# Gated cross-attention plus top-2 mixture-of-experts layer in hand-synchronised engine programs: first full version

A Trainium2 kernel in raw Bass, reviewed for correctness before it was run.

## The reference

~~~python
import numpy as np
import jax
import jax.numpy as jnp
def _softmax(x, axis=-1):
    return jax.nn.softmax(x, axis=axis)
def _gelu(x):
    return jax.nn.gelu(x, approximate=True)
def _silu(x):
    return jax.nn.silu(x)
def _sigmoid(x):
    return jax.nn.sigmoid(x)
def _layernorm(x, axis=-1, eps=1e-05):
    m = jnp.mean(x, axis=axis, keepdims=True)
    v = jnp.var(x, axis=axis, keepdims=True)
    return (x - m) / jnp.sqrt(v + eps)
def _scatter_add(tgt, idx, src, axis=0):
    return tgt.at[idx].add(src)
def _segment_sum(src, seg, n):
    return jax.ops.segment_sum(src, seg, n)
kernel_name = 'mk_flamingo_gated_d1_seqx_r4_699739'
def setup_inputs(seed: int=0):
    np.random.seed(seed)
    _w = jnp.asarray
    def _rec_inputs():
        import jax
        import jax.numpy as jnp
        _rk = jax.random.key(seed)
        x = 0.5 + 0.2887 * jax.random.normal(jax.random.fold_in(_rk, 1), (4, 512, 512), jnp.float32)
        _lenS = 512 - jax.random.randint(jax.random.fold_in(_rk, 7), (4,), 0, max(1, 512 // 4) + 1, jnp.int32)
        _lenS2 = 512 - jax.random.randint(jax.random.fold_in(_rk, 8), (4,), 0, max(1, 512 // 4) + 1, jnp.int32)
        _ctx_512P = jax.random.normal(jax.random.fold_in(_rk, 11), (4, 16, 128), jnp.float32)
        _ctx_512c = jax.random.dirichlet(jax.random.fold_in(_rk, 511), 0.3 * jnp.ones((16,), jnp.float32), (4, 512))
        _ctx_512t = jnp.einsum('bsk,bkd->bsd', _ctx_512c, _ctx_512P)
        _ctx_512t = _ctx_512t * jax.lax.rsqrt(jnp.mean(jnp.square(_ctx_512t)) + 1e-12) * 0.953939
        ctx_512 = 7.22013e-05 + 1.00017 * (_ctx_512t + 0.3 * jax.random.normal(jax.random.fold_in(_rk, 611), (4, 512, 128), jnp.float32))
        _validS = jnp.arange(512)[None, :] < _lenS[:, None]
        _validS2 = jnp.arange(512)[None, :] < _lenS2[:, None]
        _causal = jnp.tril(jnp.ones((512, 512), dtype=bool))
        mask_SxS2_bk1 = jnp.broadcast_to(_validS2[0:1, :], (512, 512))
        mask_BxS2_bf0 = jnp.logical_not(jnp.ones((4, 512), dtype=bool))
        _g = jax.random.normal(jax.random.fold_in(_rk, 9001), (2, 1), jnp.float32)
        _g = jnp.sign(_g) * jnp.maximum(jnp.abs(_g), 1.0) + (_g == 0) * 1.0
        g_xattn = _g[0]
        g_ffn = _g[1]
        return (x, ctx_512, mask_SxS2_bk1, mask_BxS2_bf0, g_xattn, g_ffn)
    x, ctx_512, mask_SxS2_bk1, mask_BxS2_bf0, g_xattn, g_ffn = _rec_inputs()
    def _L0_xattn_setup():
        import jax, jax.numpy as jnp
        import numpy as np
        B, S, H = (8, 512, 128)
        key = jax.random.key(seed)
        kq, kk, kqc, kwq, kwk = jax.random.split(key, 5)
        q = jax.random.normal(kq, (B, S, H), dtype=jnp.float32)
        k = jax.random.normal(kk, (B, S, H), dtype=jnp.float32)
        qc_score = jax.random.uniform(kqc, (B, S, S), dtype=jnp.float32)
        attn_mask = jnp.triu(jnp.ones((S, S), dtype=bool), k=1)
        key_padding_mask = jnp.zeros((B, S), dtype=bool)
        scale = 1.0 / np.sqrt(H)
        Wq = jax.random.normal(kwq, (H, H), dtype=jnp.float32) * scale
        Wk = jax.random.normal(kwk, (H, H), dtype=jnp.float32) * scale
        bq = jnp.zeros((H,), dtype=jnp.float32)
        bk = jnp.zeros((H,), dtype=jnp.float32)
        return {'q': q, 'k': k, 'attn_mask': attn_mask, 'key_padding_mask': key_padding_mask, 'qc_score': qc_score, 'Wq': Wq, 'bq': bq, 'Wk': Wk, 'bk': bk}
    _L0_xattn_all = _L0_xattn_setup()
    _L0_xattn_in = {k: v for k, v in _L0_xattn_all.items() if k in ('Wq', 'bq', 'Wk', 'bk')}
    del _L0_xattn_all
    def _L0_ffn_setup():
        import jax, jax.numpy as jnp
        import numpy as np
        B, S, D = (4, 512, 512)
        E, K, M = (8, 2, 256)
        key = jax.random.key(seed)
        k0, k1, k2, k3, k4 = jax.random.split(key, 5)
        d_scale = D ** (-0.5)
        m_scale = M ** (-0.5)
        return {'x': jax.random.normal(k0, (B, S, D), jnp.float32), 'w_gate': jax.random.normal(k1, (D, E), jnp.float32) * d_scale, 'wi_0': jax.random.normal(k2, (E, D, M), jnp.float32) * d_scale, 'wi_1': jax.random.normal(k3, (E, D, M), jnp.float32) * d_scale, 'wo': jax.random.normal(k4, (E, M, D), jnp.float32) * m_scale}
    _L0_ffn_all = _L0_ffn_setup()
    _L0_ffn_in = {k: v for k, v in _L0_ffn_all.items() if k in ('w_gate', 'wi_0', 'wi_1', 'wo')}
    del _L0_ffn_all
    return {'x': x, 'ctx_512': ctx_512, 'mask_SxS2_bk1': mask_SxS2_bk1, 'mask_BxS2_bf0': mask_BxS2_bf0, 'g_xattn': g_xattn, 'g_ffn': g_ffn, 'L0_xattn_Wq': _L0_xattn_in['Wq'], 'L0_xattn_bq': _L0_xattn_in['bq'], 'L0_xattn_Wk': _L0_xattn_in['Wk'], 'L0_xattn_bk': _L0_xattn_in['bk'], 'L0_ffn_w_gate': _L0_ffn_in['w_gate'], 'L0_ffn_wi_0': _L0_ffn_in['wi_0'], 'L0_ffn_wi_1': _L0_ffn_in['wi_1'], 'L0_ffn_wo': _L0_ffn_in['wo']}
def reference(x, ctx_512, mask_SxS2_bk1, mask_BxS2_bf0, g_xattn, g_ffn, L0_xattn_Wq, L0_xattn_bq, L0_xattn_Wk, L0_xattn_bk, L0_ffn_w_gate, L0_ffn_wi_0, L0_ffn_wi_1, L0_ffn_wo):
    import jax
    import jax.numpy as jnp
    def _L0_xattn_ref(q, k, attn_mask, key_padding_mask, qc_score, Wq, bq, Wk, bk):
        import jax, jax.numpy as jnp
        import numpy as np
        B, S, H = (8, 512, 128)
        qp = jnp.einsum('bsh,oh->bso', q, Wq) + bq
        kp = jnp.einsum('bth,oh->bto', k, Wk) + bk
        scaling = jnp.asarray(float(H) ** (-0.5), dtype=qp.dtype)
        scores = jnp.einsum('bsh,bth->bst', qp, kp) * scaling
        scores = scores * qc_score
        mask = attn_mask[None, :, :] | key_padding_mask[:, None, :]
        scores = jnp.where(mask, -jnp.inf, scores)
        return jax.nn.softmax(scores, axis=-1)
    def _L0_ffn_ref(x, w_gate, wi_0, wi_1, wo):
        import jax, jax.numpy as jnp
        import numpy as np
        B, S, D = (4, 512, 512)
        E, K, M = (8, 2, 256)
        b, s, d = x.shape
        e = w_gate.shape[1]
        xf = x.reshape(-1, d)
        logits = jnp.dot(xf, w_gate)
        top_logits, top_idx = jax.lax.top_k(logits, K)
        weights = jax.nn.softmax(top_logits, axis=-1)
        flat_idx = top_idx.reshape(-1)
        sort_order = jnp.argsort(flat_idx)
        token_ids = sort_order // K
        sorted_x = jnp.take(xf, token_ids, axis=0)
        group_sizes = jnp.bincount(flat_idx, length=E).astype(jnp.int32)
        h0 = jax.lax.ragged_dot(sorted_x, wi_0, group_sizes)
        h1 = jax.lax.ragged_dot(sorted_x, wi_1, group_sizes)
        inter = jax.nn.silu(h0) * h1
        out_sorted = jax.lax.ragged_dot(inter, wo, group_sizes)
        unsort = jnp.argsort(sort_order)
        out = jnp.take(out_sorted, unsort, axis=0).reshape(-1, K, d)
        out = jnp.einsum('tkd,tk->td', out, weights)
        return out.reshape(b, s, d)
    x = x + jnp.tanh(g_xattn[0]) * _L0_xattn_ref(ctx_512, ctx_512, mask_SxS2_bk1, mask_BxS2_bf0, _layernorm(x, axis=-1), L0_xattn_Wq, L0_xattn_bq, L0_xattn_Wk, L0_xattn_bk)
    x = x + jnp.tanh(g_ffn[0]) * _L0_ffn_ref(_layernorm(x, axis=-1), L0_ffn_w_gate, L0_ffn_wi_0, L0_ffn_wi_1, L0_ffn_wo)
    return x
_drawn_inputs = setup_inputs
def setup_inputs(seed=0):
    import zlib
    import numpy as np
    out = dict(_drawn_inputs(seed))
    spreads = {'L0_xattn_bq': (0.0, 0.1), 'L0_xattn_bk': (0.0, 0.359)}
    factors = {}
    for name, (base, spread) in spreads.items():
        noise = np.random.default_rng([zlib.crc32(name.encode()), seed]).standard_normal(out[name].shape)
        drawn = base * np.exp(spread * noise) if base else spread * noise
        out[name] = jnp.asarray(drawn.astype(out[name].dtype))
    for name, factor in factors.items():
        out[name] = (out[name] * factor).astype(out[name].dtype)
    return out
~~~

## The kernel

A first version; none has passed the check yet.

The kernel computes a gated block of masked attention modulated by a layer norm, then a top-2 expert FFN, with five engine programs tied together by explicit semaphores. Batches are double-buffered through projection, scores, softmax, residual, second norm and routing. Normed rows and per-expert weights go to a DRAM table. One-hot matmuls then sort the token-expert pairs into 39 expert-aligned tiles of 128 rows, which are gathered, run through the selected expert's weights, and scatter-added onto the residual already stored in the output.

~~~python
from contextlib import ExitStack
import concourse.bass as bass
from concourse import mybir
F32 = mybir.dt.float32
BF16 = mybir.dt.bfloat16
I32 = mybir.dt.int32
U8 = mybir.dt.uint8
ALU = mybir.AluOpType
ACT = mybir.ActivationFunctionType
AX_X = mybir.AxisListType.X
P = 128
MASKED = -1e30
ALL_MASKED = -5e29
FAR = 65536.0
EPS = 1e-5
TOP_K = 2
ROW_BUFS = 4
def dims(x, ctx, w_gate, wi_0):
    B, S, D = x.shape
    E, M = w_gate.shape[1], wi_0.shape[2]
    tokens = B * S
    return dict(
        B=B, S=S, D=D, H=ctx.shape[2], E=E, M=M, tokens=tokens, KT=S // P, NT=tokens // P,
        DC=D // P, MC=M // P, ROW=D + E,
        TILES=(TOP_K * tokens + E * (P - 1)) // P,
    )
def gated_attention_moe(nc, x, ctx_in, mask_st, mask_bt, g_attn, g_ffn, wq, bq, wk, bk,
                        w_gate, wi_0, wi_1, wo, out, rows):
    n = dims(x, ctx_in, w_gate, wi_0)
    B, S, D, H, E, M = (n[k] for k in ("B", "S", "D", "H", "E", "M"))
    tokens, KT, NT, DC, MC, ROW, TILES = (n[k] for k in ("tokens", "KT", "NT", "DC", "MC", "ROW", "TILES"))
    scale = float(H) ** -0.5
    PAIRS = TOP_K * NT
    LOOPS = (TILES - 3) // ROW_BUFS
    assert H == P and D == 512 and M == 256 and 1 + LOOPS * ROW_BUFS + 2 == TILES
    with ExitStack() as ctx:
        def sb(name, shape, dt=F32):
            return ctx.enter_context(nc.sbuf_tensor(name, shape, dt))
        def sem(name):
            return ctx.enter_context(nc.semaphore(name))
        bank = [ctx.enter_context(nc.psum_tensor(f"bank{i}", [P, 512], F32)) for i in range(8)]
        ident = sb("ident", [P, P])
        upper = sb("upper", [P, P], BF16)
        ones = sb("ones", [P, P], BF16)
        lane_row = sb("lane_row", [P, P])
        tile_row = sb("tile_row", [P, TILES])
        expert_m = sb("expert_m", [P, E])
        step_row = sb("step_row", [P, NT])
        token_rel = sb("token_rel", [P, TOP_K, NT])
        pad_row = sb("pad_row", [P, 1])
        zero_rows = sb("zero_rows", [P, ROW])
        eps_col = sb("eps_col", [P, 1])
        wqk = sb("wqk", [P, 2, P])
        wqkT = sb("wqkT", [P, 2, P])
        bqk = sb("bqk", [P, 2])
        gates = sb("gates", [P, 2])
        tgates = sb("tgates", [P, 2])
        wg_sb = sb("wg_sb", [P, DC, E])
        wi_sb = sb("wi_sb", [P, E, DC, 2 * M])
        wo_sb = sb("wo_sb", [P, E, MC, D])
        m8 = sb("m8", [P, KT, S], U8)
        kp8 = sb("kp8", [P, B, S], U8)
        mask_s = sb("mask_s", [P, KT, S])
        mask_b = sb("mask_b", [P, 2, S])
        mask_f = sb("mask_f", [P, 4, S])
        x_sb = sb("x_sb", [P, 2, KT, S])
        c_sb = sb("c_sb", [P, 2, KT, P])
        cT = sb("cT", [P, S])
        qkT = sb("qkT", [P, 2, 2, S])
        prob = sb("prob", [P, 2, KT, S])
        xn = sb("xn", [P, 2, KT, D])
        xnT = sb("xnT", [P, 2, DC, P])
        stats = sb("stats", [P, 2, KT, 6])
        mv = sb("mv", [P, 2, 2, KT, 2])
        lnv = sb("lnv", [P, 2, KT])
        rstd0 = sb("rstd0", [P, 2, KT])
        tmp = sb("tmp", [P, 2, KT])
        rstd = sb("rstd", [P, 2, 2, KT])
        shift = sb("shift", [P, 2, KT])
        smax = sb("smax", [P, 2, KT])
        esc = sb("esc", [P, 2, KT])
        ebi = sb("ebi", [P, 2, KT])
        esum = sb("esum", [P, 2, KT])
        live = sb("live", [P, KT])
        coef = sb("coef", [P, KT])
        logit = sb("logit", [P, KT, E])
        cand = sb("cand", [P, KT, E])
        eq = sb("eq", [P, KT, E])
        best = sb("best", [P, 2, KT])
        which = sb("which", [P, KT])
        gap = sb("gap", [P, KT])
        egap = sb("egap", [P, KT])
        share = sb("share", [P, 2, KT])
        wtok = sb("wtok", [P, 2, KT, E])
        chose = sb("chose", [P, TOP_K, NT, E])
        chosen = sb("chosen", [P, E, NT], BF16)
        total = sb("total", [P, E, NT])
        incl = sb("incl", [P, E * NT])
        count = sb("count", [P, E])
        cmp_c = sb("cmp_c", [P, E, NT])
        ntile = sb("ntile", [P, E])
        tend = sb("tend", [P, E])
        adj = sb("adj", [P, E])
        place = sb("place", [P, E, NT])
        pick = sb("pick", [P, TOP_K, NT, E])
        pos = sb("pos", [P, PAIRS])
        pos_i = sb("pos_i", [P, PAIRS], I32)
        hi_i = sb("hi_i", [P, PAIRS], I32)
        hi = sb("hi", [P, PAIRS])
        lo = sb("lo", [P, PAIRS])
        val = sb("val", [P, PAIRS])
        at_lane = sb("at_lane", [P, 4, P])
        at_tile = sb("at_tile", [P, 4, TILES])
        slot_row = sb("slot_row", [P, TILES], I32)
        cmp_t = sb("cmp_t", [P, TILES, E])
        eid = sb("eid", [P, TILES])
        eid_i = sb("eid_i", [P, TILES], I32)
        is_exp = sb("is_exp", [P, TILES, E])
        gidx = sb("gidx", [P, ROW_BUFS], I32)
        sidx = sb("sidx", [P, 2], I32)
        xg = xn[:, :, :, :].rearrange("p a k d -> p (a k d)")[:, 0:ROW_BUFS * ROW]\
            .rearrange("p (q n) -> p q n", q=ROW_BUFS)
        old_prob = prob[:, :, :, :].rearrange("p a k d -> p (a k d)")
        def reuse(start, width):
            return old_prob[:, start:start + 2 * width].rearrange("p (a n) -> p a n", a=2)
        xgT = reuse(0, D)
        y_sb = reuse(2 * D, D)
        gate = reuse(4 * D, M)
        inter = reuse(4 * D + 2 * M, M)
        interT = reuse(4 * D + 4 * M, M)
        wdump = sb("wdump", [P, 2, E])
        wslot = sb("wslot", [P, 2])
        ps_score = bank[0:3]
        ps_logit = bank[3]
        ps_cT = bank[4]
        ps_q, ps_k = bank[5], bank[4]
        ps_xT = bank[6:8]
        ps_within, ps_total, ps_slot = bank[0], bank[1], bank[2]
        ps_h, ps_gT, ps_iT, ps_y = bank[0:2], bank[2:4], bank[4:6], bank[6:8]
        s_w = sem("small_weights_loaded")
        s_mask = sem("masks_loaded")
        s_x = [sem(f"x_loaded_{b}") for b in range(B)]
        s_c = [sem(f"ctx_loaded_{b}") for b in range(B)]
        s_big = sem("expert_weights_loaded")
        s_const = sem("constants_made")
        s_pool = sem("pool_step")
        s_tg = sem("gates_squashed")
        s_wT = sem("wqk_transposed")
        s_wTc = sem("wqk_copied")
        s_cT = sem("ctx_transposed")
        s_cTc = sem("ctx_copied")
        s_q = sem("q_projected")
        s_k = sem("k_projected")
        s_qc = sem("q_biased")
        s_kc = sem("k_biased")
        s_sc = sem("scores_made")
        s_t1 = sem("scores_taken")
        s_mf = sem("mask_tile_made")
        s_t2 = sem("mask_tile_used")
        s_dve = sem("dve_step")
        s_var = sem("variance_ready")
        s_r0 = sem("rstd_guess")
        s_act = sem("act_step")
        s_aff = sem("exp_operands_ready")
        s_e = sem("exp_done")
        s_x1 = sem("x1_done")
        s_sh = sem("norm_operands_ready")
        s_xn = sem("xn_done")
        s_xT = sem("xn_transposed")
        s_xTc = sem("xnT_copied")
        s_lg = sem("logits_made")
        s_lgc = sem("logits_taken")
        s_gap = sem("gap_ready")
        s_egap = sem("gap_exp")
        s_wt = sem("token_weights_ready")
        s_x1st = sem("x1_stored")
        s_xnst = [sem(f"xn_stored_{i}") for i in range(2)]
        s_wst = sem("token_weights_stored")
        s_zst = sem("padding_stored")
        s_ch = sem("chosen_ready")
        s_rank = sem("ranks_made")
        s_oh = sem("pair_onehots")
        s_sl = sem("pair_summed")
        s_slot = sem("slot_rows_ready")
        s_eid = sem("tile_experts_ready")
        s_g = [sem(f"rows_gathered_{i}") for i in range(ROW_BUFS)]
        s_gT = sem("rows_transposed")
        s_gTc = sem("rowsT_copied")
        s_h = sem("hidden_made")
        s_gate = sem("gate_done")
        s_ws = sem("slot_weight_ready")
        s_in = sem("inter_done")
        s_iT = sem("inter_transposed")
        s_iTc = sem("interT_copied")
        s_y = sem("y_made")
        s_yc = sem("y_copied")
        s_sct = sem("y_scattered")
        s_gi = sem("gather_index_ready")
        s_si = sem("scatter_index_ready")
        block = ctx.enter_context(nc.Block())
        out_v = out[0:tokens, :].rearrange("(b k p) d -> b p k d", b=B, p=P)
        xn_v = rows[0:tokens, 0:D].rearrange("(b k p) d -> b p k d", b=B, p=P)
        wt_v = rows[0:tokens, D:ROW].rearrange("(b k p) d -> b p k d", b=B, p=P)
        @block.sync
        def _(sp):
            sp.dma_start(wqk[:, 0, :], wq).then_inc(s_w, 16)
            sp.dma_start(wqk[:, 1, :], wk).then_inc(s_w, 16)
            sp.dma_start(bqk[:, 0:1], bq.rearrange("(o a) -> o a", a=1)).then_inc(s_w, 16)
            sp.dma_start(bqk[:, 1:2], bk.rearrange("(o a) -> o a", a=1)).then_inc(s_w, 16)
            sp.dma_start(gates[:, 0:1], g_attn.partition_broadcast(P)).then_inc(s_w, 16)
            sp.dma_start(gates[:, 1:2], g_ffn.partition_broadcast(P)).then_inc(s_w, 16)
            def load_batch(b):
                if b >= 2:
                    sp.wait_ge(s_cT, b - 1)
                sp.dma_start(c_sb[:, b % 2], ctx_in[b].rearrange("(k p) h -> p k h", p=P)).then_inc(s_c[b], 16)
                if b >= 2:
                    sp.wait_ge(s_x1st, 16 * (b - 1))
                    sp.wait_ge(s_xn, KT * (b - 1))
                sp.dma_start(x_sb[:, b % 2], x[b].rearrange("(k p) d -> p k d", p=P)).then_inc(s_x[b], 16)
            load_batch(0)
            sp.dma_start(m8[:, :, :], mask_st.rearrange("(k p) t -> p k t", p=P)).then_inc(s_mask, 16)
            sp.dma_start(kp8[:, :, :], mask_bt.partition_broadcast(P)).then_inc(s_mask, 16)
            sp.dma_start(wg_sb[:, :, :], w_gate.rearrange("(c p) e -> p c e", p=P)).then_inc(s_w, 16)
            load_batch(1)
            def load_expert(e):
                sp.dma_start(wi_sb[:, e, :, 0:M], wi_0[e].rearrange("(c p) m -> p c m", p=P)).then_inc(s_big, 16)
                sp.dma_start(wi_sb[:, e, :, M:2 * M], wi_1[e].rearrange("(c p) m -> p c m", p=P)).then_inc(s_big, 16)
                sp.dma_start(wo_sb[:, e, :, :], wo[e].rearrange("(c p) d -> p c d", p=P)).then_inc(s_big, 16)
            for e in range(0, 2):
                load_expert(e)
            load_batch(2)
            for e in range(2, 4):
                load_expert(e)
            load_batch(3)
            for e in range(4, E):
                load_expert(e)
        @block.gpsimd
        def _(pool):
            step = [0]
            def link(ins):
                step[0] += 1
                ins.then_inc(s_pool, 1)
                pool.wait_ge(s_pool, step[0])
            link(pool.memset(ident[:, :], 0.0))
            pool.affine_select(out=ident[:, :], in_=ident[:, :], compare_op=ALU.not_equal, fill=1.0, base=0,
                               pattern=[[-1, P]], channel_multiplier=1).then_inc(s_const, 1)
            pool.memset(eps_col[:, :], EPS).then_inc(s_const, 1)
            pool.wait_ge(s_mask, 32)
            link(pool.tensor_scalar(mask_s[:, :, :], m8[:, :, :], MASKED, None, ALU.mult))
            for b in range(B):
                if b >= 2:
                    pool.wait_ge(s_mf, KT * (b - 1))
                link(pool.tensor_scalar(mask_b[:, b % 2, :], kp8[:, b, :], MASKED, None, ALU.mult))
                for k in range(KT):
                    i = b * KT + k
                    if i >= 4:
                        pool.wait_ge(s_t2, i - 3)
                    pool.tensor_tensor(mask_f[:, i % 4, :], mask_s[:, k, :], mask_b[:, b % 2, :],
                                       ALU.add).then_inc(s_mf, 1)
                if b == 0:
                    pool.iota(expert_m[:, :], [[1, E]], base=-E, channel_multiplier=0,
                              allow_small_or_imprecise_dtypes=True).then_inc(s_const, 1)
                    link(pool.memset(upper[:, :], 1.0))
                    link(pool.affine_select(out=upper[:, :], in_=upper[:, :], compare_op=ALU.is_gt, fill=0.0,
                                            base=0, pattern=[[1, P]], channel_multiplier=-1))
                    pool.memset(ones[:, :], 1.0)
                    for t, pattern, base, mult in (
                        (lane_row, [[1, P]], 0, 0), (tile_row, [[1, TILES]], 0, 0), (step_row, [[P, NT]], 0, 0),
                        (token_rel, [[0, TOP_K], [P, NT]], -tokens, 1), (pad_row, [[0, 1]], tokens, 1),
                    ):
                        pool.iota(t[:], pattern, base=base, channel_multiplier=mult,
                                  allow_small_or_imprecise_dtypes=True)
                    link(pool.memset(zero_rows[:, :], 0.0))
                    pool.dma_start(rows[tokens:tokens + P, :], zero_rows[:, :]).then_inc(s_zst, 16)
                    pool.dma_start(out[tokens:tokens + P, :], zero_rows[:, 0:D]).then_inc(s_zst, 16)
                    pool.memset(pos_i[:, :], 0).then_inc(s_const, 1)
            pool.wait_ge(s_slot, 1)
            pool.wait_ge(s_zst, 32)
            for i in range(2):
                pool.wait_ge(s_xnst[i], 16 * (B // 2))
            pool.wait_ge(s_wst, 16 * B)
            pool.wait_ge(s_x1st, 16 * B)
            tally = pool.alloc_register("waits_passed")
            pool.reg_mov(tally, 0)
            def waited():
                pool.reg_add(tally, tally, 1)
            def gather(kk, r):
                q = r % ROW_BUFS
                pool.tensor_copy(gidx[:, q:q + 1], slot_row[:, bass.ds(ROW_BUFS * kk + r, 1)]).then_inc(s_gi, 1)
                pool.wait_ge(s_gi, ROW_BUFS * kk + r + 1)
                waited()
                pool.indirect_dma_start(xg[:, q, :], None, rows,
                                        bass.IndirectOffsetOnAxis(ap=gidx[:, q:q + 1], axis=0)).then_inc(s_g[q], 16)
            def scatter(kk, r):
                q = r % 2
                pool.tensor_copy(sidx[:, q:q + 1], slot_row[:, bass.ds(ROW_BUFS * kk + r, 1)]).then_inc(s_si, 1)
                pool.wait_ge(s_si, ROW_BUFS * kk + r + 1)
                pool.wait_ge(s_yc, ROW_BUFS * kk + r + 1)
                waited()
                pool.indirect_dma_start(out, bass.IndirectOffsetOnAxis(ap=sidx[:, q:q + 1], axis=0), y_sb[:, q, :],
                                        None, compute_op=ALU.add).then_inc(s_sct, 16)
                pool.wait_ge(s_sct, 16 * (ROW_BUFS * kk + r + 1))
            for r in range(ROW_BUFS):
                gather(0, r)
            turns = (TILES - ROW_BUFS) // ROW_BUFS
            with pool.Fori(0, turns) as kk:
                for r in range(ROW_BUFS):
                    scatter(kk, r)
                    gather(kk, r + ROW_BUFS)
            for j in range(turns * ROW_BUFS, TILES):
                scatter(0, j)
                if j + ROW_BUFS < TILES:
                    gather(0, j + ROW_BUFS)
        @block.scalar
        def _(act):
            step = [0]
            def link(ins):
                step[0] += 1
                ins.then_inc(s_act, 1)
                act.wait_ge(s_act, step[0])
            act.wait_ge(s_w, 16 * 7)
            act.activation(tgates[:, :], gates[:, :], ACT.Tanh).then_inc(s_tg, 1)
            act.wait_ge(s_const, 2)
            def guess(norm, b, nth):
                act.wait_ge(s_var, nth)
                link(act.activation(lnv[:, norm, :], mv[:, norm, b % 2, :, 1], ACT.Ln, bias=eps_col[:, 0:1]))
                act.activation(rstd0[:, norm, :], lnv[:, norm, :], ACT.Exp, scale=-0.5).then_inc(s_r0, 1)
            def project_out(b):
                act.wait_ge(s_cT, b + 1)
                if b >= 1:
                    act.wait_ge(s_k, b)
                act.activation(cT[:, :], ps_cT[:, :], ACT.Copy).then_inc(s_cTc, 1)
                if b >= 2:
                    act.wait_ge(s_sc, KT * (b - 1))
                act.wait_ge(s_q, b + 1)
                act.activation(qkT[:, b % 2, 0, :], ps_q[:, :], ACT.Identity, bias=bqk[:, 0:1]).then_inc(s_qc, 1)
                act.wait_ge(s_k, b + 1)
                act.activation(qkT[:, b % 2, 1, :], ps_k[:, :], ACT.Identity, bias=bqk[:, 1:2]).then_inc(s_kc, 1)
            def exps(b):
                for k in range(KT):
                    act.wait_ge(s_aff, KT * b + k + 1)
                    act.activation(prob[:, b % 2, k, :], prob[:, b % 2, k, :], ACT.Exp, scale=esc[:, b % 2, k:k + 1],
                                   bias=ebi[:, b % 2, k:k + 1], accum_out=esum[:, b % 2, k:k + 1]).then_inc(s_e, 1)
            def norm_out(b):
                act.wait_ge(s_x1, KT * (b + 1))
                act.dma_start(out_v[b], x_sb[:, b % 2]).then_inc(s_x1st, 16)
                act.wait_ge(s_sh, b + 1)
                for k in range(KT):
                    if b >= 2 and k == 0:
                        act.wait_ge(s_xnst[b % 2], 16 * (b // 2))
                        act.wait_ge(s_xT, KT * (b - 1))
                    act.activation(xn[:, b % 2, k, :], x_sb[:, b % 2, k, :], ACT.Identity,
                                   scale=rstd[:, 1, b % 2, k:k + 1], bias=shift[:, b % 2, k:k + 1]).then_inc(s_xn, 1)
                for k in range(KT):
                    i = KT * b + k
                    act.wait_ge(s_xT, i + 1)
                    if i >= 2:
                        act.wait_ge(s_lg, i - 1)
                    act.activation(xnT[:, i % 2].rearrange("p c t -> p (c t)"), ps_xT[i % 2][:, :],
                                   ACT.Copy).then_inc(s_xTc, 1)
                    if k == 0:
                        act.wait_ge(s_xn, KT * (b + 1))
                        act.dma_start(xn_v[b], xn[:, b % 2]).then_inc(s_xnst[b % 2], 16)
            def top2_exp(b):
                act.wait_ge(s_gap, b + 1)
                act.activation(egap[:, :], gap[:, :], ACT.Exp).then_inc(s_egap, 1)
                act.wait_ge(s_wt, b + 1)
                act.dma_start(wt_v[b], wtok[:, b % 2]).then_inc(s_wst, 16)
            guess(0, 0, 1)
            project_out(0)
            for b in range(B):
                if b + 1 < B:
                    guess(0, b + 1, 2 * b + 2)
                exps(b)
                if b + 1 < B:
                    project_out(b + 1)
                guess(1, b, 2 * b + 2 + (b + 1 < B))
                norm_out(b)
                top2_exp(b)
            def rows_out(kk, r):
                j = ROW_BUFS * kk + r
                act.wait_ge(s_gT, j + 1)
                if r >= 2:
                    act.wait_ge(s_h, j - 1)
                act.activation(xgT[:, r % 2, :], ps_gT[r % 2][:, :], ACT.Copy).then_inc(s_gTc, 1)
            def silu(kk, r):
                j = ROW_BUFS * kk + r
                act.wait_ge(s_h, j + 1)
                if r >= 2:
                    act.wait_ge(s_in, j - 1)
                act.activation(gate[:, r % 2, :], ps_h[r % 2][:, 0:M], ACT.Silu).then_inc(s_gate, 1)
            rows_out(0, 0)
            rows_out(0, 1)
            silu(0, 0)
            silu(0, 1)
            with act.Fori(0, LOOPS) as kk:
                for r in range(2, 2 + ROW_BUFS):
                    rows_out(kk, r)
                    silu(kk, r)
            rows_out(0, TILES - 1)
            silu(0, TILES - 1)
        @block.tensor
        def _(pe):
            pe.wait_ge(s_w, 16 * 7)
            pe.wait_ge(s_const, 1)
            for i in range(2):
                last = pe.transpose(ps_xT[0][:, i * P:(i + 1) * P], wqk[:, i, :], ident[:, :])
            last.then_inc(s_wT, 1)
            def project(b):
                pe.wait_ge(s_c[b], 16)
                if b >= 1:
                    pe.wait_ge(s_kc, b)
                for k in range(KT):
                    last = pe.transpose(ps_cT[:, k * P:(k + 1) * P], c_sb[:, b % 2, k, :], ident[:, :])
                last.then_inc(s_cT, 1)
                pe.wait_ge(s_cTc, b + 1)
                if b == 0:
                    pe.wait_ge(s_wTc, 1)
                if b >= 1:
                    pe.wait_ge(s_qc, b)
                pe.matmul(ps_q[:, :], wqkT[:, 0, :], cT[:, :], start=True, stop=True).then_inc(s_q, 1)
                pe.matmul(ps_k[:, :], wqkT[:, 1, :], cT[:, :], start=True, stop=True).then_inc(s_k, 1)
            def scores(b):
                pe.wait_ge(s_qc, b + 1)
                pe.wait_ge(s_kc, b + 1)
                for k in range(KT):
                    i = KT * b + k
                    if i >= 3:
                        pe.wait_ge(s_t1, i - 2)
                    pe.matmul(ps_score[i % 3][:, :], qkT[:, b % 2, 0, k * P:(k + 1) * P], qkT[:, b % 2, 1, :],
                              start=True, stop=True).then_inc(s_sc, 1)
            def turn(b, k):
                i = KT * b + k
                pe.wait_ge(s_xn, i + 1)
                if i >= 2:
                    pe.wait_ge(s_xTc, i - 1)
                elif i == 0:
                    pe.wait_ge(s_wTc, 1)
                for c in range(DC):
                    last = pe.transpose(ps_xT[i % 2][:, c * P:(c + 1) * P], xn[:, b % 2, k, c * P:(c + 1) * P],
                                        ident[:, :])
                last.then_inc(s_xT, 1)
            def route(b, k):
                i = KT * b + k
                pe.wait_ge(s_xTc, i + 1)
                if k == 0 and b >= 1:
                    pe.wait_ge(s_lgc, b)
                for c in range(DC):
                    last = pe.matmul(ps_logit[:, k * E:(k + 1) * E], xnT[:, i % 2, c, :], wg_sb[:, c, :],
                                     start=(c == 0), stop=(c == DC - 1))
                last.then_inc(s_lg, 1)
            project(0)
            scores(0)
            for b in range(B):
                if b + 1 < B:
                    project(b + 1)
                turn(b, 0)
                for k in range(1, KT):
                    turn(b, k)
                    route(b, k - 1)
                route(b, KT - 1)
                if b + 1 < B:
                    scores(b + 1)
            pe.wait_ge(s_const, 4)
            pe.wait_ge(s_ch, 1)
            ch = chosen[:, :, :].rearrange("p e i -> p (e i)")
            pe.matmul(ps_total[:, 0:E * NT], ones[:, :], ch, start=True, stop=True)
            pe.matmul(ps_within[:, 0:E * NT], upper[:, :], ch, start=True, stop=True).then_inc(s_rank, 1)
            for j in range(PAIRS):
                pe.wait_ge(s_oh, j + 1)
                pe.matmul(ps_slot[:, 0:TILES], at_lane[:, j % 4, :], at_tile[:, j % 4, :],
                          start=(j == 0), stop=(j == PAIRS - 1)).then_inc(s_sl, 1)
            def rows_turn(kk, r):
                j = ROW_BUFS * kk + r
                pe.wait_ge(s_g[r % ROW_BUFS], 16 * (kk + r // ROW_BUFS + 1))
                if r >= 2:
                    pe.wait_ge(s_gTc, j - 1)
                for c in range(DC):
                    last = pe.transpose(ps_gT[r % 2][:, c * P:(c + 1) * P],
                                        xg[:, r % ROW_BUFS, c * P:(c + 1) * P], ident[:, :])
                last.then_inc(s_gT, 1)
            def expert(kk, r):
                return pe.value_load(eid_i[0:1, bass.ds(ROW_BUFS * kk + r, 1)], min_val=0, max_val=E - 1)
            def hidden(kk, r, e):
                j = ROW_BUFS * kk + r
                pe.wait_ge(s_gTc, j + 1)
                if r >= 2:
                    pe.wait_ge(s_in, j - 1)
                for c in range(DC):
                    last = pe.matmul(ps_h[r % 2][:, :], xgT[:, r % 2, c * P:(c + 1) * P],
                                     wi_sb[:, bass.ds(e, 1), c, :], start=(c == 0), stop=(c == DC - 1))
                last.then_inc(s_h, 1)
            def inter_turn(kk, r):
                j = ROW_BUFS * kk + r
                pe.wait_ge(s_in, j + 1)
                if r >= 2:
                    pe.wait_ge(s_iTc, j - 1)
                for c in range(MC):
                    last = pe.transpose(ps_iT[r % 2][:, c * P:(c + 1) * P], inter[:, r % 2, c * P:(c + 1) * P],
                                        ident[:, :])
                last.then_inc(s_iT, 1)
            def down(kk, r, e):
                j = ROW_BUFS * kk + r
                pe.wait_ge(s_iTc, j + 1)
                if r >= 2:
                    pe.wait_ge(s_yc, j - 1)
                for c in range(MC):
                    last = pe.matmul(ps_y[r % 2][:, :], interT[:, r % 2, c * P:(c + 1) * P],
                                     wo_sb[:, bass.ds(e, 1), c, :], start=(c == 0), stop=(c == MC - 1))
                last.then_inc(s_y, 1)
            pe.wait_ge(s_big, 16 * 3 * E)
            pe.wait_ge(s_eid, 1)
            rows_turn(0, 0)
            hidden(0, 0, expert(0, 0))
            rows_turn(0, 1)
            inter_turn(0, 0)
            def step_tile(kk, r, last=False):
                hidden(kk, r, expert(kk, r))
                if not last:
                    rows_turn(kk, r + 1)
                down(kk, r - 1, expert(kk, r - 1))
                inter_turn(kk, r)
            step_tile(0, 1)
            with pe.Fori(0, LOOPS) as kk:
                for r in range(2, 2 + ROW_BUFS):
                    step_tile(kk, r)
            step_tile(0, TILES - 1, last=True)
            down(0, TILES - 1, expert(0, TILES - 1))
        @block.vector
        def _(dve):
            steps = [0]
            def link(ins):
                steps[0] += 1
                ins.then_inc(s_dve, 1)
                dve.wait_ge(s_dve, steps[0])
            def bcast(ap, shape):
                return ap.to_broadcast(shape)
            def statistics(norm, b, k):
                link(dve.bn_stats(stats[:, norm, k, :], x_sb[:, b % 2, k, :]))
                ins = dve.bn_aggr(mv[:, norm, b % 2, k, :], stats[:, norm, k, :])
                if k == KT - 1:
                    ins.then_inc(s_var, 1)
            def refine(norm, b, nth):
                dve.wait_ge(s_r0, nth)
                dve.wait_ge(s_var, nth)
                y0, t = rstd0[:, norm, :], tmp[:, norm, :]
                link(dve.tensor_tensor(t, y0, y0, ALU.mult))
                link(dve.scalar_tensor_tensor(out=t, in0=mv[:, norm, b % 2, :, 1], scalar=EPS, in1=t,
                                              op0=ALU.add, op1=ALU.mult))
                link(dve.tensor_scalar(t, t, -0.5, 1.5, ALU.mult, ALU.add))
                link(dve.tensor_tensor(rstd[:, norm, b % 2, :], t, y0, ALU.mult))
            def first_norm(b):
                dve.wait_ge(s_x[b], 16)
                for k in range(KT):
                    statistics(0, b, k)
            def scores_in(b, nth):
                refine(0, b, nth)
                link(dve.tensor_scalar(esc[:, b % 2, :], rstd[:, 0, b % 2, :], scale, None, ALU.mult))
                for k in range(KT):
                    i = KT * b + k
                    dve.wait_ge(s_sc, i + 1)
                    s = prob[:, b % 2, k, :]
                    dve.scalar_tensor_tensor(out=s, in0=x_sb[:, b % 2, k, :], scalar=mv[:, 0, b % 2, k, 0:1],
                                             in1=ps_score[i % 3][:, :], op0=ALU.subtract,
                                             op1=ALU.mult).then_inc(s_t1, 1)
                    dve.wait_ge(s_t1, i + 1)
                    dve.wait_ge(s_mf, i + 1)
                    dve.tensor_tensor_reduce(s, s, mask_f[:, i % 4, :], 1.0, -3e38, ALU.add, ALU.max,
                                             smax[:, b % 2, k:k + 1]).then_inc(s_t2, 1)
                    dve.wait_ge(s_t2, i + 1)
                    dve.scalar_tensor_tensor(out=ebi[:, b % 2, k:k + 1], in0=smax[:, b % 2, k:k + 1], scalar=-1.0,
                                             in1=esc[:, b % 2, k:k + 1], op0=ALU.mult,
                                             op1=ALU.mult).then_inc(s_aff, 1)
            def residual(b):
                dve.wait_ge(s_e, KT * (b + 1))
                link(dve.tensor_scalar(live[:, :], smax[:, b % 2, :], ALL_MASKED, None, ALU.is_gt))
                link(dve.tensor_tensor(coef[:, :], esum[:, b % 2, :], live[:, :], ALU.mult))
                link(dve.reciprocal(coef[:, :], coef[:, :]))
                link(dve.tensor_tensor(coef[:, :], coef[:, :], live[:, :], ALU.mult))
                link(dve.tensor_scalar(coef[:, :], coef[:, :], tgates[:, 0:1], None, ALU.mult))
                for k in range(KT):
                    dve.scalar_tensor_tensor(out=x_sb[:, b % 2, k, :], in0=prob[:, b % 2, k, :],
                                             scalar=coef[:, k:k + 1], in1=x_sb[:, b % 2, k, :], op0=ALU.mult,
                                             op1=ALU.add).then_inc(s_x1, 1)
                    dve.wait_ge(s_x1, KT * b + k + 1)
                    statistics(1, b, k)
            def second_norm(b, nth):
                refine(1, b, nth)
                dve.scalar_tensor_tensor(out=shift[:, b % 2, :], in0=mv[:, 1, b % 2, :, 0], scalar=-1.0,
                                         in1=rstd[:, 1, b % 2, :], op0=ALU.mult, op1=ALU.mult).then_inc(s_sh, 1)
            def top2(b):
                dve.wait_ge(s_lg, KT * (b + 1))
                dve.tensor_copy(logit[:, :, :], ps_logit[:, 0:KT * E].rearrange("p (k e) -> p k e", e=E))\
                   .then_inc(s_lgc, 1)
                dve.wait_ge(s_lgc, b + 1)
                full = [P, KT, E]
                em = bcast(expert_m[:, :].unsqueeze(1), full)
                for c in range(TOP_K):
                    one = chose[:, c, b * KT:(b + 1) * KT, :]
                    link(dve.tensor_reduce(best[:, c, :], logit[:, :, :], AX_X, ALU.max))
                    link(dve.tensor_tensor(eq[:, :, :], logit[:, :, :], bcast(best[:, c, :].unsqueeze(2), full),
                                           ALU.is_equal))
                    link(dve.tensor_tensor(cand[:, :, :], eq[:, :, :], em, ALU.mult))
                    link(dve.tensor_reduce(which[:, :], cand[:, :, :], AX_X, ALU.min))
                    link(dve.tensor_tensor(one, em, bcast(which[:, :].unsqueeze(2), full), ALU.is_equal))
                    if c == 0:
                        link(dve.scalar_tensor_tensor(out=logit[:, :, :], in0=one, scalar=-1e38,
                                                      in1=logit[:, :, :], op0=ALU.mult, op1=ALU.add))
                dve.tensor_tensor(gap[:, :], best[:, 1, :], best[:, 0, :], ALU.subtract).then_inc(s_gap, 1)
                dve.wait_ge(s_egap, b + 1)
                link(dve.tensor_scalar(share[:, 0, :], egap[:, :], 1.0, None, ALU.add))
                link(dve.reciprocal(share[:, 0, :], share[:, 0, :]))
                link(dve.tensor_scalar(share[:, 0, :], share[:, 0, :], tgates[:, 1:2], None, ALU.mult))
                link(dve.tensor_tensor(share[:, 1, :], egap[:, :], share[:, 0, :], ALU.mult))
                one = [chose[:, c, b * KT:(b + 1) * KT, :] for c in range(TOP_K)]
                link(dve.tensor_tensor(eq[:, :, :], one[0], bcast(share[:, 0, :].unsqueeze(2), full), ALU.mult))
                link(dve.tensor_tensor(cand[:, :, :], one[1], bcast(share[:, 1, :].unsqueeze(2), full), ALU.mult))
                if b >= 2:
                    dve.wait_ge(s_wst, 16 * (b - 1))
                dve.tensor_tensor(wtok[:, b % 2], eq[:, :, :], cand[:, :, :], ALU.add).then_inc(s_wt, 1)
            dve.wait_ge(s_wT, 1)
            dve.tensor_copy(wqkT[:, :, :].rearrange("p a o -> p (a o)"), ps_xT[0][:, 0:2 * P]).then_inc(s_wTc, 1)
            first_norm(0)
            dve.wait_ge(s_tg, 1)
            for b in range(B):
                scores_in(b, 2 * b + 1 - (b > 0))
                if b + 1 < B:
                    first_norm(b + 1)
                if b == 0:
                    dve.wait_ge(s_const, 4)
                residual(b)
                second_norm(b, 2 * b + 2 + (b + 1 < B))
                if b + 1 < B:
                    pass
                top2(b)
            dve.tensor_tensor(chosen[:, :, :], chose[:, 0].rearrange("p i e -> p e i"),
                              chose[:, 1].rearrange("p i e -> p e i"), ALU.add).then_inc(s_ch, 1)
            dve.wait_ge(s_rank, 1)
            flat = lambda t: t[:, :, :].rearrange("p e i -> p (e i)")
            en = [P, E, NT]
            link(dve.tensor_copy(flat(total), ps_total[:, 0:E * NT]))
            link(dve.tensor_tensor_scan(incl[:, :], flat(total), flat(total), 0.0, ALU.add, ALU.bypass))
            link(dve.tensor_reduce(count[:, :], total[:, :, :], AX_X, ALU.add))
            link(dve.tensor_tensor(cmp_c[:, :, :], bcast(count[:, :].unsqueeze(2), en),
                                   bcast(step_row[:, :].unsqueeze(1), en), ALU.is_gt))
            link(dve.tensor_reduce(ntile[:, :], cmp_c[:, :, :], AX_X, ALU.add))
            link(dve.tensor_tensor_scan(tend[:, :], ntile[:, :], ntile[:, :], 0.0, ALU.add, ALU.bypass))
            link(dve.tensor_tensor(adj[:, :], tend[:, :], ntile[:, :], ALU.subtract))
            link(dve.tensor_scalar(adj[:, :], adj[:, :], float(P), -FAR, ALU.mult, ALU.add))
            last_incl = incl[:, :].rearrange("p (e i) -> p e i", e=E)[:, :, NT - 1]
            link(dve.tensor_tensor(adj[:, :], adj[:, :], last_incl, ALU.subtract))
            link(dve.tensor_tensor(adj[:, :], adj[:, :], count[:, :], ALU.add))
            link(dve.tensor_tensor(flat(place), incl[:, :], flat(total), ALU.subtract))
            link(dve.tensor_tensor(flat(place), flat(place), ps_within[:, 0:E * NT], ALU.add))
            link(dve.tensor_tensor(place[:, :, :], place[:, :, :], bcast(adj[:, :].unsqueeze(2), en), ALU.add))
            for c in range(TOP_K):
                ins = dve.tensor_tensor(pick[:, c], chose[:, c], place[:, :, :].rearrange("p e i -> p i e"), ALU.mult)
            link(ins)
            link(dve.tensor_reduce(pos[:, :], pick[:, :, :, :].rearrange("p c i e -> p (c i) e"), AX_X, ALU.add))
            link(dve.tensor_scalar(pos[:, :], pos[:, :], FAR, None, ALU.add))
            link(dve.tensor_copy(pos_i[:, :], pos[:, :]))
            link(dve.tensor_scalar(hi_i[:, :], pos_i[:, :], 7, None, ALU.arith_shift_right))
            link(dve.tensor_copy(hi[:, :], hi_i[:, :]))
            link(dve.scalar_tensor_tensor(out=lo[:, :], in0=hi[:, :], scalar=-float(P), in1=pos[:, :],
                                          op0=ALU.mult, op1=ALU.add))
            link(dve.tensor_tensor(val[:, :], token_rel[:, :, :].rearrange("p c i -> p (c i)"), lo[:, :],
                                   ALU.subtract))
            for j in range(PAIRS):
                if j >= 4:
                    dve.wait_ge(s_sl, j - 3)
                dve.tensor_scalar(at_lane[:, j % 4, :], lane_row[:, :], lo[:, j:j + 1], None, ALU.is_equal)
                dve.tensor_scalar(at_tile[:, j % 4, :], tile_row[:, :], hi[:, j:j + 1], val[:, j:j + 1],
                                  ALU.is_equal, ALU.mult).then_inc(s_oh, 1)
            te = [P, TILES, E]
            link(dve.tensor_tensor(cmp_t[:, :, :], bcast(tile_row[:, :].unsqueeze(2), te),
                                   bcast(tend[:, :].unsqueeze(1), te), ALU.is_ge))
            link(dve.tensor_reduce(eid[:, :], cmp_t[:, :, :], AX_X, ALU.add))
            link(dve.tensor_scalar(eid[:, :], eid[:, :], float(E - 1), None, ALU.min))
            dve.wait_ge(s_sl, PAIRS)
            dve.tensor_scalar(slot_row[:, :], ps_slot[:, 0:TILES], pad_row[:, 0:1], None, ALU.add).then_inc(s_slot, 1)
            dve.tensor_copy(eid_i[:, :], eid[:, :]).then_inc(s_eid, 1)
            link(dve.tensor_scalar(eid[:, :], eid[:, :], -float(E), None, ALU.add))
            link(dve.tensor_tensor(is_exp[:, :, :], bcast(expert_m[:, :].unsqueeze(1), te),
                                   bcast(eid[:, :].unsqueeze(2), te), ALU.is_equal))
            def slot_weight(kk, r):
                j = ROW_BUFS * kk + r
                q = r % ROW_BUFS
                dve.wait_ge(s_g[q], 16 * (kk + r // ROW_BUFS + 1))
                dve.scalar_tensor_tensor(out=wdump[:, r % 2, :], in0=xg[:, q, D:ROW], scalar=1.0,
                                         in1=is_exp[:, bass.ds(j, 1), :].rearrange("p a e -> p (a e)"),
                                         op0=ALU.mult, op1=ALU.mult,
                                         accum_out=wslot[:, r % 2:r % 2 + 1]).then_inc(s_ws, 1)
            def combine(kk, r):
                j = ROW_BUFS * kk + r
                dve.wait_ge(s_ws, j + 1)
                dve.wait_ge(s_gate, j + 1)
                if r >= 2:
                    dve.wait_ge(s_iT, j - 1)
                dve.scalar_tensor_tensor(out=inter[:, r % 2, :], in0=gate[:, r % 2, :], scalar=wslot[:, r % 2:r % 2 + 1],
                                         in1=ps_h[r % 2][:, M:2 * M], op0=ALU.mult, op1=ALU.mult).then_inc(s_in, 1)
            def inter_out(kk, r):
                j = ROW_BUFS * kk + r
                dve.wait_ge(s_iT, j + 1)
                if r >= 2:
                    dve.wait_ge(s_y, j - 1)
                dve.tensor_copy(interT[:, r % 2, :], ps_iT[r % 2][:, 0:M]).then_inc(s_iTc, 1)
            def y_out(kk, r):
                j = ROW_BUFS * kk + r
                dve.wait_ge(s_y, j + 1)
                if r >= 2:
                    dve.wait_ge(s_sct, 16 * (j - 1))
                dve.tensor_copy(y_sb[:, r % 2, :], ps_y[r % 2][:, :]).then_inc(s_yc, 1)
            slot_weight(0, 0)
            combine(0, 0)
            inter_out(0, 0)
            def step_tile(kk, r):
                slot_weight(kk, r)
                combine(kk, r)
                y_out(kk, r - 1)
                inter_out(kk, r)
            step_tile(0, 1)
            with dve.Fori(0, LOOPS) as kk:
                for r in range(2, 2 + ROW_BUFS):
                    step_tile(kk, r)
            step_tile(0, TILES - 1)
            y_out(0, TILES - 1)
_INS = ['x', 'ctx_512', 'mask_SxS2_bk1', 'mask_BxS2_bf0', 'g_xattn', 'g_ffn', 'L0_xattn_Wq', 'L0_xattn_bq',
        'L0_xattn_Wk', 'L0_xattn_bk', 'L0_ffn_w_gate', 'L0_ffn_wi_0', 'L0_ffn_wi_1', 'L0_ffn_wo']
def kernel(**inputs):
    import numpy as _np
    import concourse.bacc as _bacc
    from concourse import mybir as _mybir
    from concourse.bass_utils import run_bass_kernel_spmd as _run
    nc = _bacc.Bacc("TRN2", target_bir_lowering=False, num_devices=1)
    arrays, args = {}, []
    for name in _INS:
        a = _np.ascontiguousarray(inputs[name])
        arrays[f"in_{name}_dram"] = a
        args.append(nc.dram_tensor(f"in_{name}_dram", a.shape, _mybir.dt.from_np(a.dtype), kind="ExternalInput").ap())
    B, S, D = inputs['x'].shape
    E = inputs['L0_ffn_w_gate'].shape[1]
    out = nc.dram_tensor("out_0_dram", (B * S + P, D), F32, kind="ExternalOutput").ap()
    rows = nc.dram_tensor("normed_rows", (B * S + P, D + E), F32, kind="Internal").ap()
    gated_attention_moe(nc, *args, out, rows)
    r = _run(nc, [arrays], core_ids=[0])
    return r.results[0]["out_0_dram"][:B * S].reshape(B, S, D)
~~~

## The check

The check is the build for the chip, then a run in the instruction-level simulator with its race detector on. The run must end, and the outputs must be finite and agree with the reference within bounds. The ways it can end:

A. it passes
B. a data race: two accesses to the same memory (SBUF, PSUM or DRAM) that nothing orders, a PSUM bank conflict among them
C. a semaphore race: a wait that different increments can meet, or an increment or clear that is not ordered with a wait and can change what the wait sees
D. deadlock or hang: instructions wait on each other for ever, whether the build finds the cycle, the simulator stops, or the run times out
E. NaN or inf turns up in an output or on the way
F. wrong values: finite, but they differ from the reference by more than the check allows
G. a read of memory that was never written or still holds another tile's data, or an access out of bounds
H. the build refuses the kernel: no space, an operand or instruction that the hardware rules do not allow, or a check of the builder such as low-precision accumulation
I. the chip stops the program with an error

## The review, before the run

**Sizes.** TILES = 5112 // 128 = 39 and LOOPS = 9, so 1 + 36 + 2 = 39 holds. SBUF sums to about 209.4 KB per partition against roughly 213 KB usable. The eight PSUM tensors fill the eight banks exactly.

**Norm counters.** DVE raises `s_var` in the order n0(0), n0(1), n1(0), n0(2), n1(1), n0(3), n1(2), n1(3). The `guess` and `refine` arguments 1, 2, 3, 4, 5, 6, 7, 8 match that order.

**PSUM.**
- The score banks are guarded by `s_t1 >= i-2`.
- Bank 4 (`ps_cT`/`ps_k`) is guarded by `s_cTc` and `s_kc`, and bank 6 by `s_wTc` and `s_xTc`.
- The expert phase reuses every bank only after its last reader. `ps_slot` (bank 2) becomes `ps_gT[0]` after `s_slot` and the gather.
- Silu and `combine` share `ps_h` but are ordered by `s_gate`.

**Loop edges.** Inside the loops `down(kk, r-1)` and `y_out(kk, r-1)` run with r-1 = 1, so their `if r >= 2` waits vanish on every trip. Both turn out to be covered.
- For j = 4kk+1, `down` waits `s_iTc >= j+1`. DVE issues that `inter_out` after `y_out(j-2)`.
- PE runs `rows_turn(j+2)` before `down(j)`. That gather was issued only after Pool waited for scatter j-2, so `y_sb` is free.
- Pool issues 39 gathers and 39 scatters. The `s_g[q]` targets agree with this, reaching 160 for tile 38.

**Routing.** Ranks, tile ends and slots are exact integers in fp32. Empty slots map to `tokens + lane`, a zeroed row, and are unique within a tile. All of `rows` and `out` is written before use.

**Aliases.** `xg` over `xn` waits for both `s_xnst` at 32. The views over `prob` come after the last `residual`.

**`eid`.** It is overwritten right after `eid_i` reads it on the same engine: a write after a read, with no wait between the two.

**DMA semaphores waited at partial totals.** The Trainium skill's "DMA: Bandwidth & Descriptors" says that completion is not FIFO per issuing engine. It also says that two DMAs in flight on one semaphore can satisfy each other's waits. Each shared semaphore therefore needs a check.
- `s_w`, `s_mask`, `s_big` and `s_zst` are waited only at their full totals.
- `s_x`, `s_c`, `s_xnst` and `s_g` are split per batch or per buffer.
- `s_x1st` is waited at 16 and 32 by SP. The store of batch 1 needs `residual(1)`, which follows `first_norm(2)`. That needs x[2], loaded only after the wait at 16. The same chain covers 32, so it is safe.
- `s_sct` is waited after every scatter.
- `s_wst` has no such chain.

**`s_wst` in detail.** ACT issues `act.dma_start(wt_v[b], wtok[:, b % 2]).then_inc(s_wst, 16)` for every batch and waits only on `s_wt`. DVE guards reuse with `dve.wait_ge(s_wst, 16 * (b - 1))` for b >= 2.

At b = 2 the target is 16, but the stores of batches 0 and 1 have both been issued. Nothing makes store 1 wait for store 0. ACT never waits on `s_wst`, and DVE's first wait on it is this one. Going by the waits on `s_wst` alone, store 1's 16, or a mixture of the two, can meet the wait while store 0 still reads `wtok[:, 0]`, which DVE then overwrites. Going by those waits alone, at b = 3 the target 32 can likewise be met by stores 0 and 2, or by 1 and 2.

`xn` has the same parity pattern and received two semaphores; `wtok` did not. In ordinary timing store 0 lands long before, so values would likely be right. Only a detector that treats the two completions as unordered objects. This is the place that deserves the least trust.

**Smaller doubts.**
- The matmul's moving operand `wi_sb[:, bass.ds(e, 1), c, :]` carries an extra unit dimension.
- `accum_out` on `scalar_tensor_tensor` must mean a sum.
- The `xn_v` and `wt_v` stores interleave in DRAM, disjoint by byte but not by range.

Chances: A 0.26, B 0.10, C 0.43, D 0.03, E 0.02, F 0.05, G 0.02, H 0.08, I 0.01.

Forecast: C

## The result

The version failed with a semaphore race.

~~~text
SemaphoreRace: DVE (I-2085) waits for semaphore $145 token_weights_stored >= 32, which can be met by Activation (I-499) (incremented it to 32) and also by Activation (I-550) (incremented it to 48): on hardware the wait may pass after either.
~~~

## The repair

A later version passed the same check. Against the failing version:

~~~diff
--- before.py
+++ after.py
@@ -173,9 +173,9 @@
         s_gap = sem("gap_ready")
         s_egap = sem("gap_exp")
         s_wt = sem("token_weights_ready")
-        s_x1st = sem("x1_stored")
+        s_x1st = [sem(f"x1_stored_{i}") for i in range(2)]
         s_xnst = [sem(f"xn_stored_{i}") for i in range(2)]
-        s_wst = sem("token_weights_stored")
+        s_wst = [sem(f"token_weights_stored_{i}") for i in range(2)]
         s_zst = sem("padding_stored")
         s_ch = sem("chosen_ready")
         s_rank = sem("ranks_made")
@@ -197,6 +197,7 @@
         s_sct = sem("y_scattered")
         s_gi = sem("gather_index_ready")
         s_si = sem("scatter_index_ready")
+        s_pass = sem("waits_passed")
         block = ctx.enter_context(nc.Block())
         out_v = out[0:tokens, :].rearrange("(b k p) d -> b p k d", b=B, p=P)
         xn_v = rows[0:tokens, 0:D].rearrange("(b k p) d -> b p k d", b=B, p=P)
@@ -214,7 +215,7 @@
                     sp.wait_ge(s_cT, b - 1)
                 sp.dma_start(c_sb[:, b % 2], ctx_in[b].rearrange("(k p) h -> p k h", p=P)).then_inc(s_c[b], 16)
                 if b >= 2:
-                    sp.wait_ge(s_x1st, 16 * (b - 1))
+                    sp.wait_ge(s_x1st[b % 2], 16 * (b // 2))
                     sp.wait_ge(s_xn, KT * (b - 1))
                 sp.dma_start(x_sb[:, b % 2], x[b].rearrange("(k p) d -> p k d", p=P)).then_inc(s_x[b], 16)
             load_batch(0)
@@ -278,12 +279,10 @@
             pool.wait_ge(s_zst, 32)
             for i in range(2):
                 pool.wait_ge(s_xnst[i], 16 * (B // 2))
-            pool.wait_ge(s_wst, 16 * B)
-            pool.wait_ge(s_x1st, 16 * B)
-            tally = pool.alloc_register("waits_passed")
-            pool.reg_mov(tally, 0)
+                pool.wait_ge(s_wst[i], 16 * (B // 2))
+                pool.wait_ge(s_x1st[i], 16 * (B // 2))
             def waited():
-                pool.reg_add(tally, tally, 1)
+                pool.sem_inc(s_pass, 1)
             def gather(kk, r):
                 q = r % ROW_BUFS
                 pool.tensor_copy(gidx[:, q:q + 1], slot_row[:, bass.ds(ROW_BUFS * kk + r, 1)]).then_inc(s_gi, 1)
@@ -343,7 +342,7 @@
                                    bias=ebi[:, b % 2, k:k + 1], accum_out=esum[:, b % 2, k:k + 1]).then_inc(s_e, 1)
             def norm_out(b):
                 act.wait_ge(s_x1, KT * (b + 1))
-                act.dma_start(out_v[b], x_sb[:, b % 2]).then_inc(s_x1st, 16)
+                act.dma_start(out_v[b], x_sb[:, b % 2]).then_inc(s_x1st[b % 2], 16)
                 act.wait_ge(s_sh, b + 1)
                 for k in range(KT):
                     if b >= 2 and k == 0:
@@ -365,7 +364,7 @@
                 act.wait_ge(s_gap, b + 1)
                 act.activation(egap[:, :], gap[:, :], ACT.Exp).then_inc(s_egap, 1)
                 act.wait_ge(s_wt, b + 1)
-                act.dma_start(wt_v[b], wtok[:, b % 2]).then_inc(s_wst, 16)
+                act.dma_start(wt_v[b], wtok[:, b % 2]).then_inc(s_wst[b % 2], 16)
             guess(0, 0, 1)
             project_out(0)
             for b in range(B):
@@ -616,7 +615,7 @@
                 link(dve.tensor_tensor(eq[:, :, :], one[0], bcast(share[:, 0, :].unsqueeze(2), full), ALU.mult))
                 link(dve.tensor_tensor(cand[:, :, :], one[1], bcast(share[:, 1, :].unsqueeze(2), full), ALU.mult))
                 if b >= 2:
-                    dve.wait_ge(s_wst, 16 * (b - 1))
+                    dve.wait_ge(s_wst[b % 2], 16 * (b // 2))
                 dve.tensor_tensor(wtok[:, b % 2], eq[:, :, :], cand[:, :, :], ALU.add).then_inc(s_wt, 1)
             dve.wait_ge(s_wT, 1)
             dve.tensor_copy(wqkT[:, :, :].rearrange("p a o -> p (a o)"), ps_xT[0][:, 0:2 * P]).then_inc(s_wTc, 1)
~~~

## Which parts matter

Each of these was run through the same check:

- only the part of the repair at lines 200 to 200 (from `block = ctx.enter_context(nc.Block())`) of the failing version: failed with a semaphore race, as before

## Why

All four stores of `wtok` post to one semaphore. ACT runs `act.dma_start(wt_v[b], wtok[:, b % 2]).then_inc(s_wst, 16)` once per batch, after `act.wait_ge(s_wt, b + 1)`, and never waits on `s_wst` itself. `wtok` has two halves. Before DVE rewrites a half it runs `dve.wait_ge(s_wst, 16 * (b - 1))`, for b = 2 and b = 3.

**The message.** The target 32 is 16 * (3 - 1), so the reported wait is DVE's at b = 3, before it overwrites `wtok[:, 1]`. That half must first have been read by store 1. Counted by 16s, the increment to 32 (I-499) is store 1 and the increment to 48 (I-550) is store 2.

Store 2 is already issued when DVE reaches this wait. ACT's program puts `top2_exp(2)` before `exps(3)`. DVE's `residual(3)` waits for `s_e`, which `exps(3)` raises, and `top2(3)` follows `residual(3)`.

No wait orders store 1's completion before store 2's increments. No target on `s_wst` up to and including this one needs the whole of store 1. The count can therefore reach 32 with some of store 2's increments while store 1 still reads `wtok[:, 1]`. The tool's objection is that the wait may pass after either store.

**The lines that cure it.** These are the two-element `s_wst` list, `.then_inc(s_wst[b % 2], 16)`, `dve.wait_ge(s_wst[b % 2], 16 * (b // 2))` and Pool's final wait per half.
- At b = 2 the wait is `s_wst[0] >= 16`. The only other store on that semaphore is store 2, which needs `s_wt >= 3`. DVE raises that only after this wait.
- At b = 3 the wait is `s_wst[1] >= 16`. Store 3 needs `s_wt >= 4`, again raised only afterwards.

Each of these two DVE targets then has exactly one store that can meet it. This orders the data and does not merely silence the check. Pool's targets of `16 * (B // 2)` = 32 per half are full totals.

**The other lines.**
- Splitting `s_x1st` is not needed by the code's own order. SP's wait at 16 precedes its load of x[2]. DVE's `first_norm(2)` needs that load and stands before `residual(1)`, which store 1 of `x_sb` needs. The same chain covers 32. No run kept `s_x1st` whole beside a split `s_wst`.
- `s_pass` and `pool.sem_inc(s_pass, 1)` replace a register tally that nothing but its own `reg_add` reads. The hunk that only declares `s_pass` was run alone and failed with a semaphore race as before.

The `s_wst` lines alone were not run, so it is by argument only that they cure the reported race, and nothing shown says whether the later code needs the change in Pool's program.

**What is not settled.** The printed message names only the wait at 32, not the wait at b = 2 (target 16, stores 0 and 1). Nothing shown says why.

## On a chip

It could do harm on a chip: DVE could overwrite `wtok[:, 1]` while store 1 still reads it, and some of batch 1's rows in DRAM could then carry batch 3's expert weights. The Trainium skill's "DMA: Bandwidth & Descriptors" says that DMAs in flight on one semaphore can fill each other's counts, and reports stale data from this on trn2. Store 1 is issued nearly two batches of work before the wait, so a wrong result would probably be rare; this was not run.

## The review in hindsight

The review forecast C and named the semaphore and the cause. The deciding step was to check every DMA semaphore waited at a partial total for a chain that orders its stores, ending in "`s_wst` has no such chain". It found such a chain for `s_x1st`, and the tool's message names only `token_weights_stored`.

It worked the b = 2 wait (target 16) in detail and gave the b = 3 wait one sentence: "the target 32 can likewise be met by stores 0 and 2, or by 1 and 2". The tool reported the b = 3 wait.

One step was left short. It wrote that "the stores of batches 0 and 1 have both been issued" without the proof. The proof is ACT's program order, with `top2_exp(b - 1)` before `exps(b)`, together with DVE's wait on `s_e` in `residual(b)`.

## What to carry to other kernels

When several DMAs post to one semaphore and a wait uses a partial total, list every DMA that can already be issued at that wait. If more than one subset can reach the target, the wait does not say which transfer landed. For a buffer with two halves, give each half its own semaphore, and check that the next store on it cannot be issued until the wait has passed. For a semaphore that stays shared, check whether the consumer's own wait holds back the next DMA, or whether the wait is for the full total.
